# A change to a kernel

A Trainium2 kernel in raw Bass. Each change is traced through the code before it is run; then its result is given, and at the end why.

## The inputs

From the reference program:

~~~python
kernel_name = 'mk_conv_seq_d2_conv_nhwc64_r4_99efa2'
~~~

The reference program's inputs, by name, type and shape:

~~~text
x: float32 [4, 64, 64, 16]
L0_conv_g1: float32 [16]
L0_conv_b1: float32 [16]
L0_conv_g2: float32 [16]
L0_conv_b2: float32 [16]
L0_conv_w_te: float32 [16, 32]
L0_conv_b_te: float32 [32]
L0_conv_w_fc: float32 [64, 64]
L0_conv_b_fc: float32 [64]
L0_conv_w_tp: float32 [32, 16]
L0_conv_b_tp: float32 [16]
L0_conv_w_fe: float32 [16, 32]
L0_conv_b_fe: float32 [32]
L0_conv_w_dw: float32 [3, 3, 1, 32]
L0_conv_b_dw: float32 [32]
L0_conv_w_fp: float32 [32, 16]
L0_conv_b_fp: float32 [16]
L1_conv_w_hidden: float32 [16, 192]
L1_conv_w_qkv: float32 [3, 3, 192, 192]
L1_conv_w_out: float32 [64, 16]
L1_conv_ln1_scale: float32 [16]
L1_conv_ln1_bias: float32 [16]
L1_conv_ln2_scale: float32 [64]
L1_conv_ln2_bias: float32 [64]
~~~

## The kernel

This version passes the check below. Parts that the changes do not touch are left out, as marked.

~~~python
from contextlib import ExitStack
import numpy as np
import concourse.bass as bass
from concourse import mybir
F32, BF16 = mybir.dt.float32, mybir.dt.bfloat16
ACT = mybir.ActivationFunctionType
ALU = mybir.AluOpType
AX = mybir.AxisListType
P = 128
NB, S, C = 4, 64, 16
G2 = NB // 2
H0 = 32
U = S // 2 + 1
S2 = S + 2
HID = 192
CH = HID // 3
# ... lines 17 to 20 left out
FULL = P // C
# ... lines 22 to 27 left out
WJ = NX + 2
KW = WJ * C + WJ
WARM = 7
FPN = 96
# ... lines 32 to 44 left out
WTS, NWTS = columns(("teT", NB * C), ("te", H0), ("fc", 4 * H0), ("fc2", 4 * H0), ("vecs", len(VECS)), ("tp", 2 * C), ("fe", H0),
                    ("bfe", H0), ("dw", 3 * NX * H0), ("wfp", FPN), ("wo", 2 * C), ("b_tp", C), ("b_fp", C), ("hid", 2 * H0))
def constants():
# ... lines 48 to 84 left out
    put("ident", np.eye(P))
# ... lines 86 to 90 left out
    pr, pc = np.meshgrid(np.arange(8), np.arange(8), indexing="ij")
    ang = lambda f: 2 * np.pi * (f[0] * pr + f[1] * pc).ravel() / 8
    fr, fi, ir, ii = (np.zeros((32, 64)) for _ in range(4))
    for s, f in enumerate(slots):
        fr[s], fi[s] = np.cos(ang(f)), -np.sin(ang(f))
        ir[s], ii[s] = 2 * np.cos(ang(f)) / 64, -2 * np.sin(ang(f)) / 64
    for s, (f, h) in enumerate(((real[0], real[1]), (real[2], real[3])), start=len(slots)):
# ... lines 98 to 101 left out
    put("fq", np.tile(np.concatenate([fr, fi, fr, fi]).T, (2, 1)))
    put("fk", np.tile(np.concatenate([fr, fi, fi, fr]).T, (2, 1)))
    pair = (np.arange(32) >= len(slots))[:, None]
    put("inv4", np.concatenate([ir, np.where(pair, ii, -ir), np.where(pair, 0, ii), np.where(pair, 0, ii)]))
# ... lines 106 to 114 left out
def laid_out(i):
# ... lines 116 to 126 left out
    for n, v in enumerate(VECS):
# ... lines 128 to 132 left out
    for h in range(2):
        put("wo", i["L1_conv_w_out"], CH * h, C * h)
    put("fe", i["L0_conv_w_fe"])
    put("bfe", i["L0_conv_b_fe"][None])
    for dy in range(3):
        for xx in range(NX):
            for dx in range(3):
                j = xx + dx
                for row, n in ((j * C, C), (WJ * C + j, 1)):
                    put("dw", np.broadcast_to(i["L0_conv_w_dw"][dy, dx], (n, H0)), row, H0 * (NX * dy + xx))
    put("b_tp", np.broadcast_to(i["L0_conv_b_tp"], (P, C)))
    put("b_fp", np.broadcast_to(i["L0_conv_b_fp"], (P, C)))
    for q in range(2):
        put("hid", i["L1_conv_w_hidden"][:, 96 * q:96 * q + 96].T, at=H0 * q)
    wq = i["L1_conv_w_qkv"].transpose(2, 1, 0, 3).reshape(2, HID // 2, TAPS * HID).transpose(1, 0, 2)
    norm2 = np.concatenate([np.broadcast_to(i["L1_conv_" + v], (P, CH)) for v in ("ln2_scale", "ln2_bias")], 1)
    return w, np.ascontiguousarray(wq), np.ascontiguousarray(norm2)
def two_blocks(nc, x, weights, wqkv, first, more, taps, ones_rows, norm2, out):
    with ExitStack() as ctx:
        def sb(name, shape, dtype=F32):
            return ctx.enter_context(nc.sbuf_tensor(name, shape, dtype))
        def sem(name):
            return ctx.enter_context(nc.semaphore(name))
        psum = ctx.enter_context(nc.psum_tensor("psum", [P, 8 * 512], F32))
        bank = [psum[:, 512 * i:512 * i + 512] for i in range(8)]
        padded = nc.dram_tensor("padded", (SLOTS, C, NB, 8 * S2), F32, kind="Internal").ap()
        parts = nc.dram_tensor("parts", (NB, 8, 3, C, 8 * S2), BF16, kind="Internal").ap()
        kf, km, kt, wt = sb("kf", [P, NFIRST]), sb("km", [P, NMORE]), sb("kt", [C, NTAPC]), sb("wt", [P, NWTS])
        def const(name, rows=P):
            for place, k in ((FIRST, kf), (MORE, km), (TAPC, kt), (WTS, wt)):
                if name in place:
                    lo, hi = place[name]
                    return k[0:min(rows, k.shape[0]), lo:hi]
        def vec(name, rows=P):
            n = WTS["vecs"][0] + VECS.index(name)
            return wt[0:rows, n:n + 1]
        xt = sb("xt", [P, G2, S, C])
        x1 = sb("x1", [P, G2, S, C])
        x2 = sb("x2", [P, G2, S, C])
# ... lines 172 to 197 left out
        wq = sb("wq", [HID // 2, 2, TAPS, HID])
        wfold = x2[:, 0, :, :].rearrange("p x c -> p (x c)")[:, 0:2 * HID]
        w9 = sb("w9", [C, 2, HID])
        w9s = sb("w9s", [C, 3, HID], BF16)
        wc = sb("wc", [P, HID])
        wc9 = sb("wc9", [P, HID], BF16)
        tr9 = sb("tr9", [P, 2, 3, 10, S2], BF16)
        eps = sb("eps", [P, 2 + 10])
        tile = sb("tile", [P, 2, 4, P])
        tile9 = sb("tile9", [P, 2, 4, P // 2])
        tile9_bf = tile9[:, :, :, :].rearrange("p i t n -> p (i t n)").bitcast(BF16).rearrange("p (i t n) -> p i t n", i=2, t=4)
        ln2 = sb("ln2", [P, 2, CH])
# ... lines 210 to 217 stand in the diff
        qkv = [a.rearrange("p (e t n) -> p e t n", e=2, t=4) for a in
               (spec[:, 0:8 * HID], spec[:, 8 * HID:16 * HID], flat(sq)[:, 0:8 * HID], flat(x1)[:, 0:8 * HID])]
        fin = flat(sq)[:, 8 * HID:8 * HID + 512].rearrange("p (i n) -> p i n", i=2)
        ot = xt
        ld_x0, ld_x1, ld_first, ld_more, ld_taps, ld_w, ld_q, ld_ones = map(
            sem, "ld_x0 ld_x1 ld_first ld_more ld_taps ld_w ld_q ld_ones".split())
        ready0, zero9, tr_zero = sem("ready0"), sem("zero9"), sem("tr_zero")
        smix_done, te_mm, dw_w_mm, wc_mm, wfold_ready, w9_ready, w9_split, wc_ld = map(
            sem, "smix_done te_mm dw_w_mm wc_mm wfold_ready w9_ready w9_split wc_ld".split())
# ... lines 227 to 234 left out
        dw_mm, gelu2, fp_mm, x2_done = sem("dw_mm"), sem("gelu2"), sem("fp_mm"), sem("x2_done")
        tr_mm, tr_ev = sem("tr_mm"), sem("tr_ev")
# ... lines 237 to 239 left out
        im_ld = [[sem(f"im_ld{b2}{th}") for th in range(2)] for b2 in range(2)]
        tiled, qkv_mm, qkv_ev = sem("tiled"), sem("qkv_mm"), sem("qkv_ev")
        f_mm, k_ev, prod, o_mm = sem("f_mm"), sem("k_ev"), sem("prod"), sem("o_mm")
        o_centred, o_squared, o_var, o_sd, o_norm, gated = map(sem, "o_centred o_squared o_var o_sd o_norm gated".split())
        yt_mm, yt_ev, pj_mm, pj_ev, out_add, out_st = map(sem, "yt_mm yt_ev pj_mm pj_ev out_add out_st".split())
        ld_n2, gated_last, tiled9 = sem("ld_n2"), sem("gated_last"), sem("tiled9")
        block = ctx.enter_context(nc.Block())
        def spans(n):
            return slice(512 * n, min(512 * n + 512, UV))
# ... lines 249 to 252 left out
        def f1_evac(copy, j):
            g, c4 = divmod(j, 4)
            src = f1_bank(j)[:, 0:4 * 2 * U].rearrange("p (c b u) -> p c b u", c=4, b=2)
            return copy(f1[:, :, 2 * g:2 * g + 2, 4 * c4:4 * c4 + 4].rearrange("p u b c -> p c b u"), src)
        def mix_bank(n, turn):
            return bank[(4, 5, 6, 7, 0, 1)[(NB * n + turn) % 6]]
        def w_evac(copy, j):
            g, t4 = divmod(j, 4)
            src = bank[t4][0:WJ * C, :].rearrange("p (t b y) -> p t b y", t=4, b=2)
            return copy(uw[0:WJ * C, 4 * t4:4 * t4 + 4, 2 * g:2 * g + 2, 1:S + 1], src)
        def xs(h):
            return slice(S // 2 * h, S // 2 * (h + 1))
# ... lines 265 to 268 left out
        def part_of(i, b2):
            return tr9[:, b2, i, 1:9, 1:S + 1]
        def left_of(g, b2):
            return xc[:, g].rearrange("p x c -> p (x c)").rearrange("p (b t y) -> p b t y", b=2, t=8)[:, b2]
# ... lines 273 to 276 left out
        def where(n):
            j, r = divmod(n, 4)
            w, b2 = divmod(j, 2)
            return w // 2, w % 2, b2, r // 2, r % 2
        def chunk_landed(engine, n):
            g, th, b2, _, _ = where(n)
            if n % 4 == 0:
                engine.wait_ge(im_ld[b2][th], 16 * CHUNK_LOADS * (g + 1))
        def gather_into(copy, dst, src, e, n):
            g, th, b2, p, yh = where(n)
            for h in range(2):
# ... lines 288 to 293 stand in the diff
            return w // 2, slice(x0, x0 + 16)
        def unit_after(i):
            return 2 * (i // 4) + i % 4 - 2 if i >= 0 and i % 4 >= 2 else None
# ... lines 297 to 303 stand in the diff
        @block.sync
        def _(sp_):
            xin = x.rearrange("(g b) y x c -> g (b y) x c", g=G2)
            sp_.dma_start(xt[:, 0], xin[0]).then_inc(ld_x0, 16)
            sp_.dma_start(xt[:, 1], xin[1]).then_inc(ld_x1, 16)
            sp_.dma_start(km[:, :], more).then_inc(ld_more, 16)
            sp_.dma_start(wq[:, :, :, :].rearrange("p q t n -> p q (t n)"), wqkv).then_inc(ld_q, 16)
            sp_.dma_start(ln2[:, :, :].rearrange("p i c -> p (i c)"), norm2).then_inc(ld_n2, 16)
            sp_.wait_ge(wfold_ready, 1)
            for t in range(FULL):
                j, e = divmod(t, 2)
                dx, dy = divmod(t, 3)
                row = GROUPS[dy][0] + C * dx
                sp_.dma_start(wc[row:row + C, :], wfold[32 * j:32 * j + C, HID * e:HID * e + HID]).then_inc(wc_ld, 16)
            sp_.wait_ge(w9_split, 1)
            for r, (_, part) in enumerate(SPLIT):
                sp_.dma_start(wc9[C * r:C * r + C, :], w9s[:, part, :]).then_inc(wc_ld, 16)
            sp_.wait_ge(m2_mm, 5)
            sp_.dma_start(uw[WJ * C:KW, :, :, :].rearrange("p t b y -> p (t b y)"), ones_rows).then_inc(ld_ones, 16)
            def store_padded(g):
                sp_.wait_ge(tr_ev, 2 * (g + 1))
# ... lines 325 to 333 left out
            def load_taps(b, th, done):
# ... lines 335 to 338 left out
                for dy, (row, n) in enumerate(GROUPS):
                    dst = ui[row:row + n, 1 - b % 2].rearrange("p x t y -> p x (t y)")[:, :, at:at + w]
                    src = bass.AP(padded.tensor, slots[0:1, b, dy + at:dy + at + w].offset, [[NB * 8 * S2, n], [C * NB * 8 * S2, 8], [1, w]])
                    sp_.dma_start(dst, src).then_inc(done, 16)
            def load_last(b, th, done):
# ... lines 344 to 346 left out
                rows = parts[b].rearrange("s i c n -> (i c) s n")
                for row, n in GROUPS:
                    dst = ui9[row:row + n, 1 - b % 2].rearrange("p x t y -> p x (t y)")
                    sp_.dma_start(dst[:, :, at:at + w], rows[0:n, :, 2 + at:2 + at + w]).then_inc(done, 16)
            def load_chunk(g, th, b2):
                load_taps(2 * g + b2, th, im_ld[b2][th])
                load_last(2 * g + b2, th, im_ld[b2][th])
# ... lines 354 to 359 left out
            for b2 in range(2):
                load_chunk(0, 1, b2)
# ... lines 362 to 364 left out
            for th in range(2):
                for b2 in range(2):
                    sp_.wait_ge(tiled, 8 * th + 4 * b2 + 4)
                    sp_.wait_ge(tiled9, 8 * th + 4 * b2 + 4)
                    load_chunk(1, th, b2)
            ov = out.rearrange("(g b) y x c -> g (b y) x c", g=G2)
            for u in range(8):
                g, cols = unit_cols(u)
                sp_.wait_ge(out_add, u + 1)
                sp_.dma_start(ov[g, :, cols, :], ot[:, g, cols, :]).then_inc(out_st, 16)
            sp_.wait_ge(out_st, 16 * 8)
        @block.gpsimd
        def _(pool):
# ... lines 378 to 383 left out
            pool.tensor_scalar(smix[:, :], const("mask"), vec("g1"), None, ALU.mult).then_inc(smix_done, 1)
            pool.memset(tr[:, :, :, :, :], 0.0).then_inc(tr_zero, 1)
            pool.memset(tr9[:, :, :, :, :], 0.0).then_inc(zero9, 1)
            def per_channel(name):
                return const(name).rearrange("p (a c) -> p a c", a=1).broadcast_to([P, S // 2, C])
# ... lines 389 to 393 left out
            def split(left, a, part, signal):
                pool_link(pool.tensor_copy(part[0], a))
                pool_link(pool.tensor_tensor(left, a, part[0], ALU.subtract))
                pool_link(pool.tensor_copy(part[1], left))
                pool.tensor_tensor(part[2], left, part[1], ALU.subtract).then_inc(signal, 1)
            pool.wait_ge(w9_ready, 1)
            split(w9[:, 1, :], w9[:, 0, :], [w9s[:, i, :] for i in range(3)], w9_split)
            for g in range(G2):
                for h in range(2):
                    pool.wait_ge(centred, half_no(0, g, h))
                    pool.tensor_tensor(xt[:, g, xs(h)], xt[:, g, xs(h)], per_channel("b_tp"), ALU.add).then_inc(xb_done, 1)
            pool.wait_ge(m2_mm, 5)
            pool.memset(uw[0:WJ * C, :, :, 0:S2:S2 - 1], 0.0).then_inc(uw_zero, 1)
            for g in range(G2):
                for h in range(2):
                    pool.wait_ge(centred, half_no(1, g, h))
                    pool.tensor_tensor(x1[:, g, xs(h)], x1[:, g, xs(h)], per_channel("b_fp"), ALU.add).then_inc(x1b_done, 1)
            def along(i):
                return ln2[:, i:i + 1, :].broadcast_to([P, 8, CH])
            pool.wait_ge(ld_n2, 16)
            for i in range(15):
                y = oc[:, i % 3].rearrange("p (t c) -> p t c", t=8)
                pool.wait_ge(o_norm, i + 1)
                pool_link(pool.tensor_tensor(y, y, along(0), ALU.mult))
                pool_link(pool.tensor_tensor(y, y, along(1), ALU.add))
                pool.tensor_tensor(y, y, v_of(i), ALU.mult).then_inc(gated, 1)
        @block.scalar
        def _(act):
# ... lines 422 to 428 left out
            def square(k, g, halves=(0, 1)):
                for h in halves:
                    act.wait_ge(centred, half_no(k, g, h))
                    act.activation(sq[:, g, xs(h)], xc[:, g, xs(h)], ACT.Square).then_inc(squared, 1)
# ... lines 433 to 437 left out
            def part(g, i, b2):
                if i == 0:
                    act.wait_ge(zero9, 1)
                    act.wait_ge(tr_ev, 2 * g + 2)
                    if g == 1:
                        act.wait_ge(st9_dma[b2], 16 * PART_STORES)
                    act.copy(part_of(0, b2), tr[:, g, b2, 1:9, 1:S + 1]).then_inc(part_act, 1)
                else:
                    act.wait_ge(part_dve, 4 * g + b2 + 1)
                    act.copy(part_of(1, b2), left_of(g, b2)).then_inc(part_act, 1)
# ... lines 448 to 453 left out
            for j in (1, 3):
                act.wait_ge(f1_mm, j + 1)
                f1_evac(act.copy, j).then_inc(f1_act, 1)
            act.wait_ge(ld_w, 16)
            act.wait_ge(ld_taps, 16)
            act.activation(feg[:, :], const("fe", C), ACT.Copy, scale=vec("g2", C)).then_inc(fe_ready, 1)
            act.activation(brep[:, :], const("onessel", C), ACT.Copy, scale=vec("b2", C)).then_inc(fe_ready, 1)
            act.wait_ge(ld_first, 16)
            act.activation(wmix2[:, :], const("tp"), ACT.Copy, scale=const("sign")).then_inc(mix_ready, 1)
# ... lines 463 to 471 left out
            for j in (5, 7):
                act.wait_ge(f1_mm, j + 1)
                f1_evac(act.copy, j).then_inc(f1_act, 1)
            act.wait_ge(wc_mm, 1)
            act.copy(w9[:, 0, :], bank[5][0:C, 0:HID]).then_inc(w9_ready, 1)
            act.copy(wfold[:, :], bank[6][:, 0:2 * HID]).then_inc(wfold_ready, 1)
            load_table(ACT.Gelu)
            for n in range(5):
                w = spans(n).stop - spans(n).start
                for turn, b in enumerate(QUADS):
# ... lines 482 to 486 left out
            for j in (1, 2, 3):
                act.wait_ge(i1_mm, j + 1)
                act.copy(yy[:, j].rearrange("p q x -> p (q x)"), bank[j][:, :]).then_inc(i1_act, 1)
# ... lines 490 to 492 left out
            for h in range(2):
                for j in (2 * h, 2 * h + 1):
                    act.wait_ge(w_mm, j + 1)
                    w_evac(act.copy, j).then_inc(w_act, 1)
                square(1, 1, (h,))
            deviation(1, 1)
            for g in range(G2):
                load_table(ACT.Gelu)
                for j in range(4 * g, 4 * g + 4):
                    if j == 5:
                        part(0, 0, 0)
                        part(0, 0, 1)
                        part(0, 1, 0)
                    if j == 6:
                        part(0, 1, 1)
# ... lines 508 to 517 left out
                square(2, g, (0,))
                if g == 0:
                    for j in (4, 5):
                        act.wait_ge(w_mm, j + 1)
                        w_evac(act.copy, j).then_inc(w_act, 1)
                square(2, g, (1,))
                deviation(2, g)
            def gather9(n):
                chunk_landed(act, n)
# ... lines 527 to 574 stand in the diff
            def link(ins_):
                ins_.then_inc(chain, 1)
                done[0] += 1
                dve.wait_ge(chain, done[0])
            def bc(a):
                return a.rearrange("p (x a) -> p x a", a=1).broadcast_to([P, S // 2, C])
            def centre(g, h, src):
                link(dve.tensor_reduce(out=st[:, g, 0, xs(h)], in_=src[:, g, xs(h)], axis=AX.X, op=ALU.add))
                dve.scalar_tensor_tensor(out=xc[:, g, xs(h)], in0=bc(st[:, g, 0, xs(h)]), scalar=-1.0 / C, in1=src[:, g, xs(h)],
                                         op0=ALU.mult, op1=ALU.add).then_inc(centred, 1)
            def variance(k, g):
                for h in range(2):
                    dve.wait_ge(squared, half_no(k, g, h))
                    dve.tensor_reduce(out=st[:, g, 1, xs(h)], in_=sq[:, g, xs(h)], axis=AX.X, op=ALU.add).then_inc(var_sum, 1)
            def normalise(k, g, dst):
                for h in range(2):
                    dve.wait_ge(sd_done, half_no(k, g, h))
                    link(dve.reciprocal(st[:, g, 3, xs(h)], st[:, g, 2, xs(h)]))
                    dve.tensor_tensor(dst[:, xs(h)], xc[:, g, xs(h)], bc(st[:, g, 3, xs(h)]), ALU.mult).then_inc(z_done, 1)
            def split(g, i):
                dve.wait_ge(tr_mm, 2 * g + 2)
                for b2 in range(2):
                    dve.wait_ge(part_act, 4 * g + 2 * i + b2 + 1)
                    if i == 0:
                        dve.tensor_tensor(left_of(g, b2), tr[:, g, b2, 1:9, 1:S + 1], part_of(0, b2), ALU.subtract).then_inc(part_dve, 1)
                    else:
                        dve.tensor_tensor(part_of(2, b2), left_of(g, b2), part_of(1, b2), ALU.subtract).then_inc(part_dve, 1)
            def bordered(g):
                for i in range(2):
                    dve.wait_ge(tr_mm, 2 * g + i + 1)
                    dve.tensor_scalar(tr[:, g, :, 1 + 4 * i:5 + 4 * i, 1:S + 1], tr_bank(g, i)[:, :].rearrange("p (t b y) -> p b t y", t=4, b=2),
                                      vec("ln1_scale"), vec("ln1_bias"), ALU.mult, ALU.add).then_inc(tr_ev, 1)
# ... lines 607 to 634 left out
            dve.tensor_tensor(wdw[:, :, :, :].rearrange("p a b h -> p (a b) h"), const("dw", KW).rearrange("p (a h) -> p a h", h=H0),
                              bank[6][0:KW, 0:H0].rearrange("p (a h) -> p a h", a=1).broadcast_to([KW, 3 * NX, H0]), ALU.mult).then_inc(wdw_ready, 1)
            for g in range(G2):
                dve.wait_ge(xb_done, 2 * g + 2)
                for xh in range(2):
                    j = 2 * g + xh
                    cols = slice(32 * xh, 32 * xh + 32)
                    dve.wait_ge(i2_mm, j + 1)
                    o = dve.tensor_tensor(x1[:, g, cols, :], x1_bank(j)[:, :].rearrange("p (c x) -> p x c", c=C),
                                          xt[:, g, cols, :], ALU.add)
# ... lines 645 to 652 left out
            for g in range(G2):
                for j in range(4 * g, 4 * g + 4):
# ... lines 655 to 661 left out
                    dve.tensor_tensor(tx(x2), bank[j][:, 0:4 * FPN].rearrange("p (t n) -> p t n", t=4)[:, :, 0:NX * C],
                                      tx(x1), ALU.add).then_inc(x2_done, 1)
                    if j % 2 == 1:
                        dve.wait_ge(x2_done, j + 1)
                        centre(g, t4 // 2, x2)
                variance(2, g)
                normalise(2, g, xc[:, g])
                if g == 0:
                    dve.wait_ge(tr_zero, 1)
                    bordered(0)
                    for i in range(2):
                        dve.wait_ge(w_mm, 7 + i)
                        w_evac(dve.tensor_copy, 6 + i).then_inc(w_dve, 1)
                        split(0, i)
            def gather(n):
                chunk_landed(dve, n)
                if n >= 2:
                    dve.wait_ge(qkv_mm, n - 1)
                gather_into(dve.tensor_copy, tile, ui, 8, n).then_inc(tiled, 1)
            def groups(a):
# ... lines 682 to 734 stand in the diff
            def keep_warm(times, a, free=6, cols=512):
                for _ in range(times):
                    mm(bank[free][:, 0:cols], a[:, 0:P], a[:, 0:cols], start=True, stop=True)
            pe.wait_ge(ready0, 3)
            keep_warm(WARM, ht[:, U:U + 8, :].rearrange("p u n -> p (u n)"))
            pe.wait_ge(ld_w, 16)
            fc = const("fc", H0).rearrange("h (r n) -> h r n", r=2)
            for r in range(2):
                mm(bank[7][64 * r:64 * r + 64, 0:2 * H0], const("teT", H0), fc[:, r, :], start=True, stop=True)
            mm(bank[7][0:H0, 64:65], const("te", C), vec("b1", C), start=True, stop=True).then_inc(te_mm, 1)
            def depthwise_weights():
                pe.wait_ge(ld_taps, 16)
                pe.wait_ge(fe_ready, 2)
                mm(bank[6][0:KW, 0:H0], const("rep", C), feg[:, :], start=True, stop=False)
                mm(bank[6][0:KW, 0:H0], brep[:, :], const("fe", C), start=False, stop=False)
                mm(bank[6][0:KW, 0:H0], const("one1", 1), const("bfe", 1), start=False, stop=True).then_inc(dw_w_mm, 1)
            def conv_weights():
                pe.wait_ge(ld_q, 16)
                hid = const("hid", HID // 2).rearrange("p (q n) -> p q n", q=2)
                for j in range(4):
                    for q in range(2):
                        mm(bank[6][32 * j:32 * j + 32, 0:2 * HID], hid[:, q, :], wq[:, q, 2 * j:2 * j + 2, :].rearrange("p t n -> p (t n)"),
                           start=(q == 0), stop=(q == 1))
                for q in range(2):
                    last = mm(bank[5][0:32, 0:HID], hid[:, q, :], wq[:, q, FULL, :], start=(q == 0), stop=(q == 1))
                last.then_inc(wc_mm, 1)
            pe.wait_ge(ld_first, 16)
            for j in range(8):
                g, c4 = divmod(j, 4)
# ... lines 764 to 772 left out
                for c in range(4):
                    for r, name in enumerate(("f1c", "f1s")):
                        last = mm(f1_bank(j)[64 * r:64 * r + 64, 2 * U * c:2 * U * (c + 1)], planes(g)[:, 4 * c4 + c, :], const(name),
                                  start=True, stop=True)
                last.then_inc(f1_mm, 1)
# ... lines 778 to 780 left out
            for n in range(5):
                for u in range(8 * n, min(8 * n + 8, U)):
                    for r, name in enumerate(("dre", "dim")):
                        last = mm(bank[n][64 * r:64 * r + 64, S * (u % 8):S * (u % 8) + S],
                                  f1[:, u].rearrange("p b c -> p (b c)"), const(name), start=True, stop=True)
                last.then_inc(f2_mm, 1)
            def ht_step(m):
# ... lines 788 to 790 left out
                for u in range(8 * m, min(8 * m + 8, U)):
                    for r, name in enumerate(("selre", "selim") if u < U - 1 else ("nselim", "selre")):
                        last = mm(bank[3][64 * r:64 * r + 64, S * (u % 8):S * (u % 8) + S],
                                  hc[:, S * u:S * u + S], const(name), start=True, stop=True)
                last.then_inc(ht_mm, 1)
            def mix2(n):
# ... lines 797 to 800 left out
                for b in range(NB):
                    last = mm(bank[2][H0 * b:H0 * b + H0, 0:w], wmix2[:, :], gl[:, n % 2, b, 0:w], start=True, stop=True)
                last.then_inc(m2_mm, 1)
# ... lines 804 to 806 left out
            def mix1(n, again):
                w = spans(n).stop - spans(n).start
                for turn, b in enumerate(QUADS):
                    r = turn // 2 if not again else 1 - turn // 2
                    rows = slice(64 * r + 32 * (b // 2), 64 * r + 32 * (b // 2) + 32)
# ... lines 812 to 814 left out
                    last = mm(mix_bank(n, turn)[:, 0:w], wmix1[rows, b].rearrange("p s n -> p (s n)"), sp[rows, spans(n)],
                              start=(n > 0 and not again), stop=again, skip_group_check=(n == 0))
                    if again:
                        last.then_inc(m1_mm, 1)
                if not again:
                    last.then_inc(m1_half, 1)
            pe.wait_ge(f2_ev, 5)
            for turn in range(NB):
                last = mm(mix_bank(0, turn)[:, 0:1], const("fc2", H0), hb[:, 1:2], start=True, stop=True)
            last.then_inc(m1_half, 1)
# ... lines 825 to 839 left out
            def inverse_x(g):
                for j in range(2 * g, 2 * g + 2):
                    for c in range(8):
                        for b2 in range(2):
                            col = C * (2 * g + b2) + 8 * (j % 2) + c
                            for part in range(2):
                                at = 64 * b2 + 32 * part
                                last = mm(bank[j][at:at + 32, S * c:S * c + S], ht[:, part:part + 32, col],
                                          const("ev")[:, S * part:S * part + S], start=True, stop=True)
                    last.then_inc(i1_mm, 1)
            def inverse_y(g):
                pe.wait_ge(i1_dve, 1)
                pe.wait_ge(i1_act, 1 + 2 * g)
                for j in range(2 * g, 2 * g + 2):
                    cols = slice(32 * (j % 2), 32 * (j % 2) + 32)
                    src = yy[:, 2 * g:2 * g + 2, :, cols].rearrange("p j q x -> p (j q) x")
                    mm(x1_bank(j)[:, :], const("e2"), src, start=True, stop=True).then_inc(i2_mm, 1)
# ... lines 857 to 862 left out
            def windows(g):
                pe.wait_ge(z_done, half_no(1, g, 1))
                for t4 in range(4):
                    if g == 1:
                        pe.wait_ge(x2_done, t4 + 1)
                    for t in range(4):
                        x0 = NX * (4 * t4 + t)
                        last = pe.transpose(bank[t4][0:WJ * C, P * t:P * t + P], zp[:, g, x0:x0 + WJ, :].rearrange("p x c -> p (x c)"),
                                            const("ident"))
                    last.then_inc(w_mm, 1)
            def depthwise(j):
                g, t4 = divmod(j, 4)
# ... lines 875 to 883 left out
                for dy in range(3):
                    last = mm(bank[4 + t4][:, :], wdw[:, dy].rearrange("p x h -> p (x h)"), uw[0:KW, 4 * t4:4 * t4 + 4, 2 * g:2 * g + 2, dy:dy + S],
                              start=(dy == 0), stop=(dy == 2))
                last.then_inc(dw_mm, 1)
            def project(j):
                g, t4 = divmod(j, 4)
                pe.wait_ge(gelu2, j + 1)
                for t in range(4):
                    last = mm(bank[j][:, FPN * t:FPN * (t + 1)], gd[:, 4 * t4 + t, 2 * g:2 * g + 2, :].rearrange("p b y -> p (b y)"),
                              const("wfp"), start=True, stop=True)
                last.then_inc(fp_mm, 1)
            def channel_major(g):
                for i in range(2):
                    pe.wait_ge(z_done, half_no(2, g, i))
                    for t in range(4):
                        x0 = 8 * (4 * i + t)
                        last = pe.transpose(tr_bank(g, i)[:, P * t:P * t + P], xc[:, g, x0:x0 + 8, :].rearrange("p x c -> p (x c)"), const("ident"))
                    last.then_inc(tr_mm, 1)
# ... lines 902 to 915 left out
            depthwise(5)
            depthwise(6)
            project(4)
            depthwise(7)
            for j in range(5, 8):
                project(j)
            keep_warm(5, km, 2)
            pe.wait_ge(x2_done, 8)
            channel_major(1)
# ... lines 925 to 986 stand in the diff
        'L1_conv_ln1_bias', 'L1_conv_ln2_scale', 'L1_conv_ln2_bias']
def kernel(**inputs):
    import concourse.bacc as _bacc
    from concourse.bass_utils import run_bass_kernel_spmd as _run
    nc = _bacc.Bacc("TRN2", target_bir_lowering=False, num_devices=1)
    given = {name: np.asarray(inputs[name]) for name in _INS}
    w, wq, norm2 = laid_out(given)
    first, more, taps, ones = constants()
    arrays = {"x": np.ascontiguousarray(given["x"]), "weights": w, "w_qkv": wq, "first": first, "more": more, "taps": taps, "ones_rows": ones, "norm2": norm2}
# ... lines 996 to 1000 left out
~~~

## The check

Each version is built for the chip and then run in the instruction-level simulator with its race detector on. The run must end, and the outputs must be finite and agree with the reference within bounds. A version can fail by a data race, a semaphore race, a deadlock, NaN or inf, wrong values, a read of memory that it has not written, or a refusal by the build. The simulator fills memory that was never written with NaN and refuses most reads of bytes that still belong to an earlier tile.

## Change 1, to the kernel above

~~~diff
--- before.py
+++ after.py
@@ -210,8 +210,7 @@
         stat = sb("stat", [P, 2, 4, 8])
         flat = lambda a: a[:, :, :, :].rearrange("p g x c -> p (g x c)")
         spare = arena[:, UW:2 * UW]
-        kh = spare[:, 0:1024].rearrange("p (i q n) -> p i q n", i=2, q=2)
-        pr = spare[:, 1024:2048].rearrange("p (i q n) -> p i q n", i=2, q=2)
+        kh, pr = spare[:, 0:1024], spare[:, 1024:2048]
         yt = spare[:, 2048:4096].rearrange("p (i e n) -> p i e n", i=4, e=2)
         oc = flat(zp)[:, 0:3 * 512].rearrange("p (i n) -> p i n", i=3)
         oq = flat(zp)[:, 3 * 512:4 * 512]
@@ -288,6 +287,12 @@
                 a = src[:, 1 - b2, :, 4 * th + 2 * p + h, 4 * e * yh:4 * e * yh + 4 * e].rearrange("p x (t y) -> p t x y", t=4)
                 o = copy(dst[:, n % 2, 2 * h:2 * h + 2].rearrange("p a (q x y) -> p (a q) x y", q=2, x=8), a)
             return o
+        def half_banks(e):
+            return psum[:, 1024 * (1 + e):1024 * (2 + e)].rearrange("p (q s n) -> p q s n", q=2, s=2)
+        def yt_bank(i):
+            return bank[7] if i < 15 else bank[0]
+        def unit_bank(u):
+            return bank[7] if u < 15 else bank[1]
         def unit_cols(u):
             w, p = divmod(u, 2)
             x0 = 32 * (w % 2) + 16 * p
@@ -297,7 +302,7 @@
         def v_of(i):
             return qkv[i % 4][:, :, :, 2 * CH:3 * CH].rearrange("p e t c -> p (e t) c")
         def o_bank(i):
-            return bank[4 + i % 2]
+            return bank[6]
         def gd_of(j):
             g, t4 = divmod(j, 4)
             return gd[:, 4 * t4:4 * t4 + 4, 2 * g:2 * g + 2, :]
@@ -527,48 +532,62 @@
                 if n >= 2:
                     act.wait_ge(qkv_mm, n - 1)
                 gather_into(act.copy, tile9, ui9_pairs, 4, n).then_inc(tiled9, 1)
+            def conv_out(n):
+                act.wait_ge(qkv_mm, n + 1)
+                if n >= 8:
+                    act.wait_ge(gated, n // 2 - 3)
+                act.copy(qkv[n // 2 % 4][:, n % 2].rearrange("p (a t) c -> p a (t c)", a=2),
+                         psum[:, 0:1024].rearrange("p (a n) -> p a n", a=2)[:, :, 0:2 * HID]).then_inc(qkv_ev, 1)
+            def k_half(e):
+                act.wait_ge(f_mm, 16 + e)
+                act.copy(kh[:, 512 * e:512 * e + 512].rearrange("p (q n) -> p q n", q=2), half_banks(e)[:, :, 1, :]).then_inc(k_ev, 1)
+            def squares(i):
+                act.wait_ge(o_centred, i + 1)
+                if i >= 1:
+                    act.wait_ge(o_var, i)
+                act.activation(oq, oc[:, i % 3], ACT.Square).then_inc(o_squared, 1)
             gather9(0)
-            for n in range(32 + 9):
-                if n + 1 < 32:
-                    gather9(n + 1)
-                if n in (6, 7):
-                    for b2 in range(2):
-                        part(1, n - 6, b2)
-                i = (n - 5) // 2
-                if n % 2 == 1 and 0 <= i < 16:
+            for s in range(20):
+                if s < 16:
+                    gather9(2 * s + 1)
+                    conv_out(2 * s)
+                if 1 <= s < 16:
+                    if s >= 2:
+                        squares(s - 2)
+                        act.wait_ge(prod, s - 1)
+                    act.wait_ge(f_mm, s)
+                    act.copy(kh, psum[:, 2048:3072]).then_inc(k_ev, 1)
+                if s == 16:
+                    act.wait_ge(prod, 15)
+                    k_half(0)
+                    squares(14)
+                    k_half(1)
+                if s == 17:
+                    squares(15)
+                i = s - 2
+                if 0 <= i < 16:
                     act.wait_ge(o_var, i + 1)
                     act.activation(stat[:, i % 2, 2, :], stat[:, i % 2, 1, :], ACT.Sqrt, bias=eps[:, 1:2], scale=1.0 / CH).then_inc(o_sd, 1)
-                i = (n - 8) // 2
-                if n % 2 == 0 and 0 <= i < 16:
-                    act.wait_ge(yt_mm, i + 1)
-                    if i >= 4:
-                        act.wait_ge(pj_mm, unit_after(i - 2 if i % 4 < 2 else i - 4) + 1)
-                    act.copy(yt[:, i % 4].rearrange("p e n -> p (e n)"), bank[6][:, :]).then_inc(yt_ev, 1)
-                if n < 32:
-                    act.wait_ge(qkv_mm, n + 1)
-                    if n >= 8:
-                        act.wait_ge(gated, n // 2 - 3)
-                    act.copy(qkv[n // 2 % 4][:, n % 2].rearrange("p (a t) c -> p a (t c)", a=2),
-                             psum[:, 0:1024].rearrange("p (a n) -> p a n", a=2)[:, :, 0:2 * HID]).then_inc(qkv_ev, 1)
-                m = n - 1
-                if 0 <= m < 32:
-                    act.wait_ge(f_mm, m + 1)
-                    if m >= 2:
-                        act.wait_ge(prod, m - 1)
-                    act.copy(kh[:, m % 2], psum[:, 1024:2048].rearrange("p (q n) -> p q n", q=2)[:, :, 256:512]).then_inc(k_ev, 1)
-                i = (n - 4) // 2
-                if n % 2 == 0 and 0 <= i < 16:
-                    act.wait_ge(o_centred, i + 1)
-                    if i >= 1:
-                        act.wait_ge(o_var, i)
-                    act.activation(oq, oc[:, i % 3], ACT.Square).then_inc(o_squared, 1)
-                u = unit_after((n - 9) // 2)
-                if n % 2 == 1 and u is not None:
+                if s in (2, 3):
+                    for b2 in range(2):
+                        part(1, s - 2, b2)
+                u = unit_after(s - 4)
+                if u is not None:
                     act.wait_ge(pj_mm, u + 1)
                     if u >= 1:
                         act.wait_ge(out_add, u)
                     act.copy(fin[:, 0].rearrange("p (x s y) -> p x s y", x=8, s=4),
-                             bank[7][:, 0:256].rearrange("p (s x y) -> p x s y", s=4, x=8)).then_inc(pj_ev, 1)
+                             unit_bank(u)[:, 0:256].rearrange("p (s x y) -> p x s y", s=4, x=8)).then_inc(pj_ev, 1)
+                if s < 15:
+                    gather9(2 * s + 2)
+                if s < 16:
+                    conv_out(2 * s + 1)
+                i = s - 3
+                if 0 <= i < 16:
+                    act.wait_ge(yt_mm, i + 1)
+                    if i >= 4:
+                        act.wait_ge(pj_mm, unit_after(i - 2 if i % 4 < 2 else i - 4) + 1)
+                    act.copy(yt[:, i % 4].rearrange("p e n -> p (e n)"), yt_bank(i)[:, :]).then_inc(yt_ev, 1)
         @block.vector
         def _(dve):
             done = [0]
@@ -682,53 +701,67 @@
                 return a.rearrange("p (t c) -> p t c", t=8)
             def per_group(a):
                 return a.rearrange("p (t a) -> p t a", a=1).broadcast_to([P, 8, CH])
+            def centre_pair(i):
+                dve.wait_ge(o_mm, i + 1 if i < 15 else 17)
+                if i >= 3:
+                    dve.wait_ge(yt_mm, i - 2)
+                link(dve.tensor_reduce(out=stat[:, i % 2, 0, :], in_=groups(o_bank(i)), axis=AX.X, op=ALU.add))
+                dve.scalar_tensor_tensor(out=groups(oc[:, i % 3]), in0=per_group(stat[:, i % 2, 0, :]), scalar=-1.0 / CH, in1=groups(o_bank(i)),
+                                         op0=ALU.mult, op1=ALU.add).then_inc(o_centred, 1)
+            def variance_pair(i):
+                dve.wait_ge(o_squared, i + 1)
+                dve.tensor_reduce(out=stat[:, i % 2, 1, :], in_=groups(oq), axis=AX.X, op=ALU.add).then_inc(o_var, 1)
+            def normalise_pair(i):
+                y, s = groups(oc[:, i % 3]), stat[:, i % 2]
+                dve.wait_ge(o_sd, i + 1)
+                link(dve.reciprocal(s[:, 3, :], s[:, 2, :]))
+                dve.tensor_tensor(y, y, per_group(s[:, 3, :]), ALU.mult).then_inc(o_norm, 1)
+                if i == 15:
+                    dve.wait_ge(o_norm, 16)
+                    for j, op in ((0, ALU.mult), (1, ALU.add)):
+                        link(dve.tensor_tensor(y, y, ln2[:, j:j + 1, :].broadcast_to([P, 8, CH]), op))
+                    dve.tensor_tensor(y, y, v_of(i), ALU.mult).then_inc(gated_last, 1)
+            def product_half(e):
+                dve.wait_ge(k_ev, 16 + e)
+                dve.tensor_tensor(pr[:, 512 * e:512 * e + 512].rearrange("p (q n) -> p q n", q=2), half_banks(e)[:, :, 0, :],
+                                  kh[:, 512 * e:512 * e + 512].rearrange("p (q n) -> p q n", q=2), ALU.mult).then_inc(prod, 1)
+            def finish(u):
+                g, cols = unit_cols(u)
+                res = lambda a: a[:, g, cols, :].rearrange("p (h x) c -> p x h c", h=2)
+                dve.wait_ge(pj_ev, u + 1)
+                link(dve.transpose(fin[:, 1], fin[:, 0]))
+                dve.tensor_tensor(res(ot), fin[:, 1].rearrange("p (x h c) -> p x h c", x=8, h=2), res(x2), ALU.add).then_inc(out_add, 1)
             gather(0)
-            for n in range(32 + 11):
-                if n == 7:
+            for s in range(20):
+                if 2 <= s < 18:
+                    centre_pair(s - 2)
+                if s == 16:
+                    dve.wait_ge(o_mm, 15)
+                    product_half(0)
+                    product_half(1)
+                if s < 16:
+                    gather(2 * s + 1)
+                if s == 0:
+                    bordered(1)
+                if s == 3:
                     for i in range(2):
                         split(1, i)
-                if n + 1 < 32:
-                    gather(n + 1)
-                if n == 0:
-                    bordered(1)
-                i = (n - 5) // 2
-                if n % 2 == 1 and 0 <= i < 16:
-                    y, s = groups(oc[:, i % 3]), stat[:, i % 2]
-                    dve.wait_ge(o_sd, i + 1)
-                    link(dve.reciprocal(s[:, 3, :], s[:, 2, :]))
-                    o = dve.tensor_tensor(y, y, per_group(s[:, 3, :]), ALU.mult)
-                    o.then_inc(o_norm, 1)
-                    if i == 15:
-                        dve.wait_ge(o_norm, 16)
-                        for j, op in ((0, ALU.mult), (1, ALU.add)):
-                            link(dve.tensor_tensor(y, y, ln2[:, j:j + 1, :].broadcast_to([P, 8, CH]), op))
-                        dve.tensor_tensor(y, y, v_of(i), ALU.mult).then_inc(gated_last, 1)
-                m = n - 1
-                if 0 <= m < 32:
-                    dve.wait_ge(k_ev, m + 1)
-                    if m >= 2:
-                        dve.wait_ge(o_mm, m - 1)
-                    dve.tensor_tensor(pr[:, m % 2], psum[:, 1024:2048].rearrange("p (q n) -> p q n", q=2)[:, :, 0:256],
-                                      kh[:, m % 2], ALU.mult).then_inc(prod, 1)
-                i = (n - 4) // 2
-                if n % 2 == 0 and 0 <= i < 16:
-                    dve.wait_ge(o_squared, i + 1)
-                    dve.tensor_reduce(out=stat[:, i % 2, 1, :], in_=groups(oq), axis=AX.X, op=ALU.add).then_inc(o_var, 1)
-                i = (n - 3) // 2
-                if n % 2 == 1 and 0 <= i < 16:
-                    dve.wait_ge(o_mm, 2 * i + 2)
-                    if i >= 3:
-                        dve.wait_ge(yt_mm, i - 2)
-                    link(dve.tensor_reduce(out=stat[:, i % 2, 0, :], in_=groups(o_bank(i)), axis=AX.X, op=ALU.add))
-                    dve.scalar_tensor_tensor(out=groups(oc[:, i % 3]), in0=per_group(stat[:, i % 2, 0, :]), scalar=-1.0 / CH, in1=groups(o_bank(i)),
-                                             op0=ALU.mult, op1=ALU.add).then_inc(o_centred, 1)
-                u = unit_after((n - 10) // 2)
-                if n % 2 == 0 and u is not None:
-                    g, cols = unit_cols(u)
-                    res = lambda a: a[:, g, cols, :].rearrange("p (h x) c -> p x h c", h=2)
-                    dve.wait_ge(pj_ev, u + 1)
-                    link(dve.transpose(fin[:, 1], fin[:, 0]))
-                    dve.tensor_tensor(res(ot), fin[:, 1].rearrange("p (x h c) -> p x h c", x=8, h=2), res(x2), ALU.add).then_inc(out_add, 1)
+                if 2 <= s < 18:
+                    variance_pair(s - 2)
+                if s == 16:
+                    normalise_pair(14)
+                if s < 15:
+                    gather(2 * s + 2)
+                if 1 <= s < 16:
+                    dve.wait_ge(k_ev, s)
+                    if s >= 2:
+                        dve.wait_ge(o_mm, s - 1)
+                    dve.tensor_tensor(pr, psum[:, 1024:2048], kh, ALU.mult).then_inc(prod, 1)
+                if 2 <= s < 18 and s != 16:
+                    normalise_pair(s - 2)
+                u = unit_after(s - 4)
+                if u is not None:
+                    finish(u)
         @block.tensor
         def _(pe):
             mm = pe.matmul
@@ -925,62 +958,96 @@
             keep_warm(1, km, 2)
             pe.wait_ge(tr_ev, 2)
             pe.wait_ge(wc_ld, 16 * (FULL + len(SPLIT)))
-            for n in range(32 + 9):
-                if n < 32:
-                    pe.wait_ge(tiled, n + 1)
-                    pe.wait_ge(tiled9, n + 1)
-                    if n >= 1:
-                        pe.wait_ge(qkv_ev, n)
-                    for a in range(2):
-                        for h in range(2):
-                            dst = bank[a][:, HID * h:HID * h + HID]
-                            mm(dst, tile[:, n % 2, 2 * h + a, :], wc[:, :], start=True, stop=False)
-                            last = mm(dst, tile9_bf[:, n % 2, 2 * h + a, :], wc9[:, :], start=False, stop=True)
-                    last.then_inc(qkv_mm, 1)
-                m = n - 1
-                if 0 <= m < 32:
-                    pe.wait_ge(qkv_ev, m + 1)
-                    if m >= 1:
-                        pe.wait_ge(prod, m)
-                    for part, name in enumerate(("fq", "fk")):
-                        for q in range(2):
-                            rows = slice(64 * q, 64 * q + 64)
-                            last = mm(bank[2 + q][:, 256 * part:256 * part + 256], const(name)[rows],
-                                      qkv[m // 2 % 4][rows, m % 2, :, CH * part:CH * part + CH], start=True, stop=True)
-                    last.then_inc(f_mm, 1)
-                m = n - 2
-                if 0 <= m < 32:
-                    i, e = divmod(m, 2)
-                    pe.wait_ge(prod, m + 1)
-                    if e == 0 and i >= 2:
-                        pe.wait_ge(o_centred, i - 1)
+            def conv(n):
+                pe.wait_ge(tiled, n + 1)
+                pe.wait_ge(tiled9, n + 1)
+                if n >= 1:
+                    pe.wait_ge(qkv_ev, n)
+                for a in range(2):
+                    for h in range(2):
+                        dst = bank[a][:, HID * h:HID * h + HID]
+                        mm(dst, tile[:, n % 2, 2 * h + a, :], wc[:, :], start=True, stop=False)
+                        last = mm(dst, tile9_bf[:, n % 2, 2 * h + a, :], wc9[:, :], start=False, stop=True)
+                last.then_inc(qkv_mm, 1)
+            def forward(i):
+                pe.wait_ge(qkv_ev, 2 * i + 2)
+                if i == 0:
+                    pe.wait_ge(x2_done, 8)
+                else:
+                    pe.wait_ge(prod, i)
+                for part, name in enumerate(("fq", "fk")):
                     for q in range(2):
-                        last = mm(o_bank(i)[64 * q:64 * q + 64, 256 * e:256 * e + 256], const("inv4"), pr[:, m % 2, q, :], start=True, stop=True)
-                    last.then_inc(o_mm, 1)
-                i = (n - 7) // 2
-                if n % 2 == 1 and 0 <= i < 16:
-                    if i == 0:
-                        pe.wait_ge(tr_ev, 4)
-                    else:
-                        pe.wait_ge(yt_ev, i)
-                    if i < 15:
-                        pe.wait_ge(gated, i + 1)
-                    else:
-                        pe.wait_ge(gated_last, 1)
-                    for t in range(4):
-                        last = pe.transpose(bank[6][:, P * t:P * t + P], oc[:, i % 3, P * t:P * t + P], const("ident"))
-                    last.then_inc(yt_mm, 1)
-                u = unit_after((n - 8) // 2)
-                if n % 2 == 0 and u is not None:
-                    w, p = divmod(u, 2)
-                    pe.wait_ge(yt_ev, (n - 8) // 2 + 1)
-                    if u >= 1:
-                        pe.wait_ge(pj_ev, u)
-                    for b2 in range(2):
-                        for e in range(2):
-                            q = 2 * b2 + e
-                            last = mm(bank[7][32 * q:32 * q + 32, 0:256], const("wo"), yt[:, 2 * b2 + p, e, :], start=True, stop=True)
-                    last.then_inc(pj_mm, 1)
+                        rows = slice(64 * q, 64 * q + 64)
+                        src = qkv[i % 4][rows, :, :, CH * part:CH * part + CH].rearrange("p e t c -> p (e t) c")
+                        last = mm(bank[2 + 2 * part + q][:, :], const(name)[rows], src, start=True, stop=True)
+                last.then_inc(f_mm, 1)
+            def forward_half(e):
+                pe.wait_ge(qkv_ev, 31 + e)
+                pe.wait_ge(prod, 15)
+                for part, name in enumerate(("fq", "fk")):
+                    for q in range(2):
+                        rows = slice(64 * q, 64 * q + 64)
+                        last = mm(half_banks(e)[:, q, part, :], const(name)[rows], qkv[3][rows, e, :, CH * part:CH * part + CH], start=True, stop=True)
+                last.then_inc(f_mm, 1)
+            def inverse(i):
+                pe.wait_ge(prod, i + 1)
+                if i == 0:
+                    pe.wait_ge(tr_ev, 4)
+                else:
+                    pe.wait_ge(o_centred, i)
+                for q in range(2):
+                    last = mm(o_bank(i)[64 * q:64 * q + 64, :], const("inv4"), pr[:, 512 * q:512 * q + 512], start=True, stop=True)
+                last.then_inc(o_mm, 1)
+            def inverse_half(e):
+                pe.wait_ge(prod, 16 + e)
+                pe.wait_ge(o_centred, 15)
+                for q in range(2):
+                    last = mm(o_bank(15)[64 * q:64 * q + 64, 256 * e:256 * e + 256], const("inv4"), pr[:, 512 * e + 256 * q:512 * e + 256 * q + 256],
+                              start=True, stop=True)
+                last.then_inc(o_mm, 1)
+            def pixel_minor(i):
+                if i == 0:
+                    pe.wait_ge(tr_ev, 4)
+                else:
+                    pe.wait_ge(yt_ev, i)
+                    if unit_after(i - 1) is not None:
+                        pe.wait_ge(pj_ev, unit_after(i - 1) + 1)
+                if i < 15:
+                    pe.wait_ge(gated, i + 1)
+                else:
+                    pe.wait_ge(gated_last, 1)
+                for t in range(4):
+                    last = pe.transpose(yt_bank(i)[:, P * t:P * t + P], oc[:, i % 3, P * t:P * t + P], const("ident"))
+                last.then_inc(yt_mm, 1)
+            def to_output(u, i):
+                w, p = divmod(u, 2)
+                pe.wait_ge(yt_ev, i + 1)
+                if u >= 1:
+                    pe.wait_ge(pj_ev, u)
+                for b2 in range(2):
+                    for e in range(2):
+                        q = 2 * b2 + e
+                        last = mm(unit_bank(u)[32 * q:32 * q + 32, 0:256], const("wo"), yt[:, 2 * b2 + p, e, :], start=True, stop=True)
+                last.then_inc(pj_mm, 1)
+            for s in range(20):
+                if s < 16:
+                    conv(2 * s)
+                if 1 <= s < 16:
+                    forward(s - 1)
+                if s == 16:
+                    for e in range(2):
+                        forward_half(e)
+                    for e in range(2):
+                        inverse_half(e)
+                u = unit_after(s - 4)
+                if u is not None:
+                    to_output(u, s - 4)
+                if s < 16:
+                    conv(2 * s + 1)
+                if 3 <= s < 19:
+                    pixel_minor(s - 3)
+                if 1 <= s < 16:
+                    inverse(s - 1)
 _INS = ['x', 'L0_conv_g1', 'L0_conv_b1', 'L0_conv_g2', 'L0_conv_b2', 'L0_conv_w_te', 'L0_conv_b_te', 'L0_conv_w_fc',
         'L0_conv_b_fc', 'L0_conv_w_tp', 'L0_conv_b_tp', 'L0_conv_w_fe', 'L0_conv_b_fe', 'L0_conv_w_dw', 'L0_conv_b_dw',
         'L0_conv_w_fp', 'L0_conv_b_fp', 'L1_conv_w_hidden', 'L1_conv_w_qkv', 'L1_conv_w_out', 'L1_conv_ln1_scale',
~~~

### Trace

**1. Hunks in order.**
- `kh, pr` lose their `m % 2` slots and become flat 1024-column slices of `spare`. The byte range is unchanged.
- New `half_banks(e)` covers banks 2,3 for e=0 and 4,5 for e=1. `yt_bank` gives bank 7, or bank 0 for i=15. `unit_bank` gives bank 7 for u<15.
- `o_bank` goes from banks 4/5 alternating to bank 6 alone.
- The ACT loop is recast from 41 trips over n to 20 trips over s. It touches `qkv_ev`, `k_ev`, `o_squared`, `o_sd`, `part_act`, `pj_ev`, `yt_ev`, `tiled9`.
- The DVE loop is recast likewise. It touches `o_centred`, `o_var`, `o_norm`, `prod`, `out_add`, `tiled`, and the calls `bordered(1)` and `split(1, i)`.
- The PE loop is recast. `forward` fills banks 2 to 5, `inverse` fills bank 6, and `pixel_minor` and `to_output` share bank 7.

**2. Shapes and banks of the paired transform.** `forward(i)` writes `bank[2 + 2 * part + q][:, :]`: q parts in banks 2,3 and k parts in banks 4,5. The moving operand is [64, 8, 64], which is 512 columns and one full bank of fp32. ACT reads `psum[:, 2048:3072]` (banks 4,5) and DVE reads `psum[:, 1024:2048]` (banks 2,3). In both, column 512*q starts half q, which matches `pr[:, 512 * q:512 * q + 512]` in `inverse`. The DVE product has one PSUM input and one SBUF input, and the Trainium skill's PSUM page allows one PSUM tensor input. The halves agree as well: `pr` at 512e + 256q is written by `product_half` and read by `inverse_half`.

**3. Can bank 6 be overwritten before it is read?** `inverse(i)` waits `o_centred >= i`, so `centre_pair(i-1)` has read bank 6. `inverse(0)` waits `tr_ev >= 4`. Pair 15 waits `o_mm >= 17`, from 15 whole inverses plus two halves. The count fits.

**4. Bank 7 shared by transposes and outputs.** `pixel_minor(i)` waits `yt_ev >= i` and, after a unit, `pj_ev` for that unit. `to_output(u, i)` waits `yt_ev >= i + 1`. At s=6, `to_output(0, 2)` waits `yt_ev` 3, and `pixel_minor(3)` then waits `pj_ev` 1. Both orders are held by semaphores. u never passes 7, so `bank[1]` is never chosen.

**5. Loop on ACT, DVE and PE, first trips.**
- s=0: DVE does `gather(0)`, `gather(1)`, `bordered(1)` (`tr_ev` reaches 4), `gather(2)`. `gather(2)` waits `qkv_mm >= 1`, met by `conv(0)`. ACT does `gather9(0)`, `gather9(1)`, `conv_out(0)`, `gather9(2)`, `conv_out(1)`. PE does `conv(0)`, `conv(1)`.
- s=1: PE does `conv(2)`, then `forward(0)` on `qkv_ev >= 2`. ACT copies `kh` on `f_mm >= 1`, giving `k_ev` 1. DVE multiplies, giving `prod` 1. PE runs `inverse(0)`, giving `o_mm` 1.
- s=2: DVE `centre_pair(0)` sets `o_centred` 1. ACT runs `squares(0)`, setting `o_squared` 1, and copies `kh`. DVE `variance_pair(0)` sets `o_var` 1. ACT's sqrt for i=0 waits `o_var >= 1` and passes. ACT then runs `part(1, 0, 0)` and `part(1, 0, 1)`.

**6. Value of `part_act` on leaving s=2.** The block 0 calls `part(0,0,0)`, `part(0,0,1)`, `part(0,1,0)`, `part(0,1,1)` give 4. The two calls at s=2 give 6. Lines 448-453 and 508-517 are left out. The printed waits (`4 * g + 2 * i + b2 + 1`) expect exactly this numbering: 5 and 6 for g=1, i=0, then 7 and 8 for g=1, i=1.

**7. Trip s=3: does the split fit with the reordered statistics?** DVE order at s=3 is:
- `centre_pair(1)`, setting `o_centred` 2;
- `gather(7)`;
- `if s == 3: for i in range(2): split(1, i)`;
- only then `variance_pair(1)`.

`split(1, 0)` waits `part_act` 5 and 6, both met, and raises `part_dve` to 6. `split(1, 1)` waits `part_act >= 4 + 2 + 0 + 1 = 7`.

ACT order at s=3 is:
- `gather9(7)` and `conv_out(6)`;
- `squares(1)` on `o_centred >= 2` (met) and `o_var >= 1` (met);
- the `kh` copy on `prod >= 2` and `f_mm >= 3`;
- then `i = s - 2` = 1: `act.wait_ge(o_var, i + 1)`, which is `o_var >= 2`;
- only after the sqrt, `if s in (2, 3): ... part(1, s - 2, b2)`, whose `part(1, 1, 0)` would raise `part_act` to 7.

**8. Can anything else release either wait?** `o_var` is raised only in `variance_pair`. Before DVE reaches `split`, only `variance_pair(0)` has run, so it stands at 1. The second increment lies behind `split(1, 1)` on the DVE queue. `part_act` 7 comes from `part(1, 1, 0)`, which lies behind the sqrt's wait on the ACT queue. Each engine issues in its own program order, and the skill's PSUM page calls the ScalarE and VectorE queues strict FIFO. So ACT waits on DVE and DVE waits on ACT. In the removed loop at n=7, ACT called `part(1, 1, b2)` before the sqrt wait, so the old split had its increments. The new code puts the parts after that wait.

**9. Does an earlier access matter first?** Up to this point `kh` is guarded by `prod`, `pr` by `o_mm`, and banks 2 to 5 by `prod` in `forward`. The `tile` slots are guarded by `qkv_mm`. No unordered access shows in the printed lines of s=0 to 3. `tr_bank` is in left-out lines. However, `conv(2)` waits `tiled >= 3`, and `gather(2)` stands after `bordered(1)` on DVE, so banks 2 to 5 are ordered after that read too.

**10. Remaining tail, briefly.** At s=16, DVE runs `centre_pair(14)` before its product halves. ACT's `squares(14)` between `k_half(0)` and `k_half(1)` therefore has its `o_centred` 15, and no cycle arises there. At s=17, `centre_pair(15)` needs `o_mm` 17 and `yt_mm` 13, both reachable. Trips 18 and 19 send out units 6 and 7 in order. The only cycle found is at s=3.

**11. Weighing.** The cycle in step 7 does not depend on timing: on every schedule ACT stops at `o_var >= 2` and DVE at `part_act >= 7`. PE, Pool and the output DMAs then run out of increments, and no output is stored. The bank and layout changes all close. The forecast is a hang in the fourth trip of the merged loop.

Verdict before the run: it deadlocks (chance of passing: 3 in 100).

### Result

The version deadlocked.

~~~text
DeadlockException: Deadlock detected!
simulate(): machine quiescent with 23 timeline(s) still parked — deadlock:
  core 0 I-1184: parked on SemWait { wait: SyncWait { sync_type: semaphore, id: 167, ant_name: Some("part_act"), wait_mode: sem_ge_imm, wait_value: Some(7), wait_reg: None }, receive_overhead_ns: 7 }
  core 0 I-130: parked on SemWait { wait: SyncWait { sync_type: semaphore, id: 168, ant_name: Some("part_dve"), wait_mode: sem_ge_imm, wait_value: Some(7), wait_reg: None }, receive_overhead_ns: 0 }
  core 0 I-2264: parked on SemWait { wait: SyncWait { sync_type: semaphore, id: 178, ant_name: Some("prod"), wait_mode: sem_ge_imm, wait_value: Some(3), wait_reg: None }, receive_overhead_ns: 12 }
  core 0 I-245: parked on SemWait { wait: SyncWait { sync_type: semaphore, id: 184, ant_name: Some("o_norm"), wait_mode: sem_ge_imm, wait_value: Some(2), wait_reg: None }, receive_overhead_ns: 35 }
[cut]
~~~

## Trying a fix

Step 7 already found this fault. The message's `part_act` 7 is DVE's wait in `split(1, 1)`, and `part_dve` 7 likely belongs to a store. ACT's `o_var` 2 would fall in the cut part. The repair must put `part(1, 1, b2)` before that sqrt wait.

~~~diff
--- before.py
+++ after.py
@@ -565,11 +565,11 @@
                 if s == 17:
                     squares(15)
+                if s in (2, 3):
+                    for b2 in range(2):
+                        part(1, s - 2, b2)
                 i = s - 2
                 if 0 <= i < 16:
                     act.wait_ge(o_var, i + 1)
                     act.activation(stat[:, i % 2, 2, :], stat[:, i % 2, 1, :], ACT.Sqrt, bias=eps[:, 1:2], scale=1.0 / CH).then_inc(o_sd, 1)
-                if s in (2, 3):
-                    for b2 in range(2):
-                        part(1, s - 2, b2)
                 u = unit_after(s - 4)
                 if u is not None:
~~~

At s=3 `split(1, 0)` brings `part_dve` to 6, the ACT parts bring `part_act` to 8, and `split(1, 1)` ends before `variance_pair(1)` raises `o_var` to 2. No count changes. At s=2 the parts need `tr_ev` 4 and the old stores, both independent of the sqrt. The later trips and the tail close when traced. A race in left-out aliases of `spare` or in the left-out stores is the remaining risk. Chance of passing: 87 in 100.

The patched version passed the check.

The run confirms that the reordered ACT queue ends and gives values within bounds; the patched version was not run on a chip. The patch cures the cycle and keeps the merged loop. It gives up some freedom: the sqrt of trips 2 and 3 now queues behind the parts, and in trip 2 so also behind their waits for `tr_ev` and the old stores. In trip 3 its dependence on the splits is not new, since `variance_pair(1)` already stands behind both on DVE. Placing `split(1, i)` behind `variance_pair` on DVE would also serve, so the "must" before the patch was too strong. The owner of the `part_dve` 7 wait was a guess at left-out lines.

## Why change 1 failed

The deciding rule is the one step 8 rests on: each engine meets its waits in its own program order, so an increment queued behind a parked wait cannot come. Before the change, ACT called `part(1, 1, b2)` at n=7 ahead of that trip's sqrt wait, and DVE raised `o_var` to 2 at n=6, ahead of `split` at n=7. Either order alone kept the two queues compatible, and the change reversed both. A chip would hang too (not run): the debugging page of the Trainium skill names an unsatisfiable set of semaphore waits as a cause of hangs.

The trace in hindsight. Step 7 decided it by setting the two queues of trip 3 side by side, and step 8 closed it by finding no other source for either increment. Both hold. The printed part of the message shows only the `part_act` side; ACT's wait on `o_var` rests on the code and on the pass of the patch. Step 8 names only the ACT order of the removed loop and misses that DVE's order was safe as well. The parked wait agrees with step 6's count. Step 9 closed the `tr_bank` question by the order of `gather(2)` behind `bordered(1)`, without its definition printed. The failing run did not reach the later trips of steps 3, 4 and 10; the pass of the patched version settles them for the simulator only. No second fault showed.

To carry over. When work is reordered on engines that wait for each other, as when loops are merged into fewer trips, list the waits and increments on every queue involved in order, and check that no wait's increment stands behind a wait that needs this queue's later work.
